# A change to a kernel

A Trainium2 kernel in raw Bass. Each change is traced through the code before it is run; then its result is given, and at the end why.

## The inputs

The reference program's inputs, by name, type and shape:

~~~text
x: float32 [32, 128, 128]
cond_512: float32 [32, 64]
itok_BxS_0_999: int32 [32, 128]
itok_BxS_0_4: int32 [32, 128]
cond_64: float32 [32, 64]
fside_Bx32_0: float32 [32, 32]
mask_BxS_ik0: int32 [32, 128]
L0_cond_k_aff_w: float32 [128, 64]
L0_cond_k_aff_b: float32 [128]
L0_cond_k_w: float32 [128, 128]
L0_cond_k_b: float32 [128]
L0_cond_o_aff_w: float32 [128, 64]
L0_cond_o_aff_b: float32 [128]
L0_cond_o_w: float32 [128, 128]
L0_cond_o_b: float32 [128]
L0_ffn_sim_matrix: float32 [128, 16]
L0_ffn_gates: float32 [16]
L0_ffn_q_proj: float32 [16, 128, 128]
L0_ffn_k_proj: float32 [16, 128, 128]
L0_ffn_v_proj: float32 [16, 128, 128]
L0_ffn_o_proj: float32 [16, 128, 128]
L1_cond_pw_g: float32 [125, 128]
L1_cond_pw_b: float32 [125, 128]
L1_cond_cp_g: float32 [5, 128]
L1_cond_cp_b: float32 [5, 128]
L1_cond_tm_g: float32 [5, 128]
L1_cond_tm_b: float32 [5, 128]
L1_cond_ms_g: float32 [3, 128]
L1_cond_ms_b: float32 [3, 128]
L1_cond_mem_W1: float32 [64, 128]
L1_cond_mem_b1: float32 [128]
L1_cond_mem_W2: float32 [128, 128]
L1_cond_mem_b2: float32 [128]
L1_cond_mem_g: float32 [128]
L1_cond_mem_be: float32 [128]
L1_cond_noi_W1: float32 [64, 128]
L1_cond_noi_b1: float32 [128]
L1_cond_noi_W2: float32 [128, 128]
L1_cond_noi_b2: float32 [128]
L1_cond_noi_g: float32 [128]
L1_cond_noi_be: float32 [128]
L1_cond_res_W1: float32 [32, 128]
L1_cond_res_b1: float32 [128]
L1_cond_res_W2: float32 [128, 128]
L1_cond_res_b2: float32 [128]
L1_cond_res_g: float32 [128]
L1_cond_res_be: float32 [128]
L1_cond_int_W1: float32 [768, 128]
L1_cond_int_b1: float32 [128]
L1_cond_int_W2: float32 [128, 128]
L1_cond_int_b2: float32 [128]
L1_cond_int_g: float32 [128]
L1_cond_int_be: float32 [128]
L1_cond_aw: float32 [6]
L1_ffn_router_w: float32 [8, 128]
L1_ffn_w_gate: float32 [8, 256, 128]
L1_ffn_w_up: float32 [8, 256, 128]
L1_ffn_w_down: float32 [8, 128, 256]
~~~

## The kernel

This version passes the check below. Parts that the changes do not touch are left out, as marked.

~~~python
from contextlib import ExitStack
import concourse.bass as bass
from concourse import mybir
F32 = mybir.dt.float32
F32R = mybir.dt.float32r
I32 = mybir.dt.int32
U32 = mybir.dt.uint32
ALU = mybir.AluOpType
ACT = mybir.ActivationFunctionType
AX = mybir.AxisListType.X
P = 128
NBATCH = 32
NTOK = NBATCH * P
TILES = 4
BLK = TILES * P
NBLK = NTOK // BLK
HEADS = 16
HD = P // HEADS
E0 = 16
E1 = 8
HID = 256
GROUP = NBLK // 2
EXPERT_ROWS = GROUP * BLK
MTILES = 2 * GROUP * BLK // P + E1 - 1
SORTED_ROWS = E1 * EXPERT_ROWS + (E1 - 1) * P
PAD_ROWS = 2 * MTILES * P
ROW = P + 2
XS_RING = 10
RES_RING = 8
RING = 3
QH = 4
LO = 32
# ... lines 33 to 38 left out
    def at(self, b, name):
        return self.sem, b * len(self.names) + self.place[name] + 1
    def up(self, b, name):
        self.n += 1
        assert self.at(b, name)[1] == self.n, (name, b, self.n)
        return self.sem, 1
class Once:
    def __init__(self, engine):
        self.engine, self.reached = engine, {}
    def wait_ge(self, sem, value):
        if value > self.reached.get(id(sem), 0):
            self.engine.wait_ge(sem, value)
            self.reached[id(sem)] = value
def view(ap, offset, dims):
    return bass.AP(ap.tensor, ap.offset + offset, [list(ap.ap[0])] + dims)
# ... lines 54 to 62 left out
def finish(*stages):
    while stages:
        stages = [stage for stage in stages if next(stage, False)]
def col(j):
    return slice(j * P, (j + 1) * P)
def tiles_of(ap):
    return ap.rearrange("p (t f) -> p t f", t=TILES)
def numbered(*stems):
    out = []
    for s in stems:
        out += [s] if isinstance(s, str) else [f"{s[0]}{k}" for k in range(s[1])]
# ... lines 74 to 80 stand in the diff
PROD = (-39, -35, -33, -32)
# ... lines 82 to 92 stand in the diff
    with ExitStack() as ctx:
        build(nc, ins, out, ctx)
def build(nc, ins, out, ctx):
    def semaphore(name):
        return ctx.enter_context(nc.semaphore(name))
    def signal(name, *steps):
        return Signal(semaphore(name), *steps)
    def whole(name, shape, dt=F32):
        return ctx.enter_context(nc.sbuf_tensor(name, shape, dt))[:]
# ... lines 102 to 104 left out
    def placed(where, layer, name, shape, dt=F32):
# ... lines 106 to 108 left out
        first = at_word.get((where, layer), 0)
# ... lines 110 to 113 left out
    def at(where, layer, name, shape, dt=F32):
        return placed(where, layer, name, shape, dt)[0]
    def several(n, where, layer, name, shape, dt=F32):
        return [at(where, layer, f"{name}{k}", shape, dt) for k in range(n)]
    bank = [ctx.enter_context(nc.psum_tensor(f"bank{k}", [P, 512], F32))[:] for k in range(8)]
    banks4 = [tiles_of(b) for b in bank]
    const = whole("const", [P, 272])
    ident, ones, iota = const[:, 0:128], const[:, 128:256], const[:, 256:272]
    sel_raw = whole("sel_raw", [LO + E0, E0])
    sel = whole("sel", [LO + E0, E0, P], F32R)
    x1 = whole("x1", [P, NBATCH, P])
    p0 = whole("p0", [P, 298])
    aw = whole("aw", [P, 6])
    p1 = whole("p1", [P, 1833])
    tabs_raw = whole("tabs_raw", [LO + 8, 3, P])
    idval = whole("idval", [LO + 8, 1])
    tok_ids = whole("tok_ids", [P, NBATCH], I32)
# ... lines 131 to 137 stand in the diff
    H, J, O = "heads", "projections", "outputs"
    wqkv = [at(J, 0, f"wqkv{h}", [P, E0, 3, P], F32R) for h in ("hi", "lo")]
    x0T = several(3, J, 0, "x0T", [P, BLK])
    lg = at(J, 0, "lg", [P, TILES, E0 + 1])
# ... lines 142 to 177 left out
    qT = several(3, O, 0, "qT", [P, BLK])
    pexp = at(O, 0, "pexp", [P, TILES, P])
    stage = [*qT, pexp.rearrange("p t s -> p (t s)")]
    v_tok = pexp
# ... lines 182 to 188 stand in the diff
    gates_rows, aw_rows, sim = p0[:, 260:276], p0[:, 276:282], p0[:, 282:298]
    demod = [norms[:, 0:32], norms[:, 32:64]]
    wff = at(J, 1, "wff", [P, E1, 2, 3 * HID], F32R)
    wff_byte = region[J]
    w_raw = nc.alloc_sbuf_tensor_at("w_raw", [P, E1, 2, 3 * HID], F32, offset=wff_byte)[:]
    W1 = p1[:, 0:768].rearrange("p (k o) -> p k o", k=6)
    W2, routerT, b2_rows = p1[:, 768:896], p1[:, 896:904], p1[:, 904:1032]
    mlp_W2 = [p1[:, 1032 + 128 * i:1160 + 128 * i] for i in range(3)]
    mlp_b2 = [p1[0:NBATCH, 1416 + 128 * i:1544 + 128 * i] for i in range(3)]
    pcol = {n: p1[:, 1800 + i:1801 + i] for i, n in enumerate(
# ... lines 199 to 201 left out
    upper, first_row, before_first = p2[:, 0:128], p2[:, 128:136], p2[:, 136:144]
# ... lines 203 to 209 left out
    mlp_o = at(H, 1, "mlp_o", [NBATCH, 3, P])
# ... lines 211 to 213 left out
    mlp_T = at(H, 1, "mlp_T", [P, 3, NBATCH])
    Wx = at(H, 1, "Wx", [P, P])
    base = at(H, 1, "base", [P, NBATCH])
    tabT = at(H, 1, "tabT", [P, 3, LO + 8])
    s1T, s1T_byte = placed(H, 1, "s1T", [P, BLK])
    tabs = [at(H, 1, "tabs_hl", [LO + 8, 4, P], F32R),
            nc.alloc_sbuf_tensor_at("tabs_tmp", [LO + 8, 4, P], F32R, offset=s1T_byte)[:]]
    bias_raw = at(H, 1, "bias_raw", [LO + 8, P])
    ids, ids_byte = zip(*(placed(H, 1, f"ids{k}", [LO + 8, BLK], I32) for k in range(2)))
    onehot = [nc.alloc_sbuf_tensor_at(f"onehot{k}", [LO + 8, BLK], F32R, offset=ids_byte[k])[:] for k in range(2)]
# ... lines 224 to 226 left out
    rstd = several(2, H, 1, "rstd", [P, 4, TILES])
    z1 = at(H, 1, "xn", [P, TILES, P])
    z2 = at(H, 1, "pn", [P, TILES, P])
    fT = several(3, H, 1, "fT", [P, BLK])
    gT = [fT[0], fT[1], at(H, 1, "gT", [P, BLK])]
    h2 = at(H, 1, "h2", [P, TILES, P])
    yT = at(H, 1, "yT", [P, BLK])
    yx = [at(H, 1, "yx0", [P, TILES, 2, ROW]), at(J, 1, "yx1", [P, TILES, 2, ROW])]
    rl = at(H, 1, "rl", [P, TILES, E1])
    top1 = at(H, 1, "top1", [P, TILES, 8])
    topi1 = at(H, 1, "topi1", [P, TILES, 8], U32)
# ... lines 238 to 244 stand in the diff
    pos = several(2, H, 1, "pos", [P, 2, TILES], U32)
    filled = at(H, 1, "filled", [P, E1])
    n_tiles = at(H, 1, "n_tiles", [1, E1], I32)
    tile_sum = at(H, 1, "tile_sum", [1, E1 + 1, E1])
# ... lines 249 to 264 left out
    sorted_rows = [nc.dram_tensor(f"sorted{k}", (SORTED_ROWS, ROW), F32, kind="Internal").ap() for k in range(2)]
    planes = nc.dram_tensor("planes", (PAD_ROWS + 2 * NTOK, P), F32, kind="Internal").ap()
    loaded = {n: semaphore("ld_" + n) for n in ("const", "p64", "p0", "sel", "x1", "p1", "tabs", "idval", "tok",
                                                "pm64", "pm32", "p2")}
# ... lines 269 to 274 left out
    rows_written = [semaphore(f"rows_written{k}") for k in range(NBLK)]
# ... lines 276 to 297 left out
    route_act = signal("route_act", "square", "exp", "hi", "wT")
    route_pe = signal("route_pe", "logits", "turned")
    route_dve = signal("route_dve", *numbered(
# ... lines 301 to 308 left out
    qk_ready = signal("qk_ready", "q", "k")
    attn_act = signal("attn_act", *numbered(("q", 3), ("p", 4), "pT", "vT", "hi"))
# ... lines 311 to 317 stand in the diff
                                            ("n", 9), ("z", 3), "base", ("t", 6), "bias", ("hi", 4),
                                            ("tmp", 4), ("lo", 4), "marks", "filled"))
    cond_act = signal("cond_act", *numbered(("h", 3), ("T", 3)))
    tab_zeroed = signal("tab_zeroed", "tabT")
    ff_hi, ff_lo_dve, ff_lo = signal("ff_hi", "w"), signal("ff_lo_dve", "w"), signal("ff_lo", "w")
    norm_dve = signal("norm_dve", *["n1" + n for n in NORM], *["n2" + n for n in NORM])
    norm_act = signal("norm_act", *numbered(("n1z", 4), ("n2z", 4)))
    pn_pool = signal("pn_pool", "scaled", "shifted")
    feat_pe = signal("feat_pe", "t1", "t2", "tab2", "tab1", "t0", "tab0", "mixed", "h2")
    feat_act = signal("feat_act", *numbered("f1", "f2", "f0", ("s", 4)))
# ... lines 328 to 334 stand in the diff
                                            "before", "places", "place", "filled", "pos"))
    weights_dve = signal("weights_dve", "w0", "w1")
    map_dve = signal("map_dve", "counts", "tiles", "reset", "sum", "first", "reached", "expert", "starts", "start",
# ... lines 338 to 355 left out
    def cond_due(g, offset, stage_of):
        return stage_of(COND_AT.index(g - offset)) if g - offset in COND_AT else iter(())
    def tile_at(g, offset):
        for group, first in enumerate(TILES_AT):
            if 0 <= g - offset - first < MTILES:
                return MTILES * group + g - offset - first
        return -1
# ... lines 363 to 370 stand in the diff
        return choice_bank(b)[:, 64 + E1 * first:64 + E1 * last]
    def z_used(n):
# ... lines 373 to 396 left out
    def _(e):
        w = Once(e)
        def turn(dst, src):
            return e.transpose(dst, src, ident)
# ... lines 401 to 436 left out
        def logits(b):
# ... lines 438 to 441 left out
            for j in range(TILES):
                e.matmul(bank[7][:, 32 * j:32 * j + E0], x0[:, col(j)], sn, start=True, stop=True)
                i = e.matmul(bank[7][:, 32 * j + E0:32 * j + E0 + 1], x0sq[:, col(j)], ones[:, 0:1], start=True,
                             stop=True)
            i.then_inc(*route_pe.up(b, "logits"))
        def weights_turned(b):
# ... lines 448 to 453 stand in the diff
        def spread(n):
            b, k = divmod(n, E0)
            w.wait_ge(*setup_dve.at(0, "sel"))
            w.wait_ge(*route_act.at(b, "wT"))
            if n >= 1:
                w.wait_ge(*z_made.at(n - 1, "z"))
            e.matmul(bank[3], sel[:, k, :], wT[b % 2], start=True, stop=True).then_inc(
# ... lines 461 to 471 left out
        def project_lo(n):
            k = n % E0
            w.wait_ge(*z_split.at(n, "z"))
            for i in range(3):
                ins_ = e.matmul(bank[i], wqkv[0][:, k, i, :], zl[n % RING], start=False, stop=k == E0 - 1)
                if k == E0 - 1 and i < 2:
                    ins_.then_inc(*qk_ready.up(n // E0, ("q", "k")[i]))
            ins_.then_inc(*projected.up(n, "z"))
        def scores(b):
# ... lines 481 to 486 stand in the diff
        def p_turned(b):
            w.wait_ge(*attn_act.at(b, "p3"))
# ... lines 489 to 501 left out
        def project_out(b, k):
            j, four = k // 4, k % 4
            es = slice(4 * four, 4 * four + 4)
            ob = bank[4 + k % 2]
            w.wait_ge(*weight_lo.at(len(w_parts) - 1, "w"))
            w.wait_ge(*attn_dve.at(b, "lo"))
            if b > 0 or k > 1:
                n = 16 * b + k - 2
                w.wait_ge(*out_act.at(n // 16, f"e{4 * (n % 16) + 3}"))
            hi, lo = oh[b % 2][:, col(j)], ol[b % 2][:, col(j)]
            e.matmul(ob, hi, wo[0][:, es, :], start=True, stop=False)
# ... lines 513 to 519 stand in the diff
                ins_ = e.matmul(bank[7][:, 32 * i:32 * i + 32], wt, s, start=True, stop=True)
            ins_.then_inc(*cond_pe.up(0, "first"))
        def cond_second():
            w.wait_ge(*cond_act.at(0, "h2"))
            for i in range(3):
                ins_ = e.matmul(bank[7][0:NBATCH, 128 * i:128 * i + 128], mlp_h[:, i, :], mlp_W2[i], start=True,
                                stop=True)
# ... lines 527 to 550 stand in the diff
            i.then_inc(*feat_pe.up(b, "t1"))
        def turned_2(b):
            w.wait_ge(*feat_act.at(b, "f1"))
            w.wait_ge(*out_dve.at(b, "whole3"))
# ... lines 555 to 557 left out
        def turned_0(b):
# ... lines 559 to 562 left out
            i.then_inc(*feat_pe.up(b, "t0"))
        def table(b, k):
            w.wait_ge(*cond_dve.at(0, "lo3"))
            w.wait_ge(*feat_dve.at(b, "onehot"))
# ... lines 567 to 602 stand in the diff
            i.then_inc(*y_pe.up(b, "router"))
# ... lines 604 to 618 stand in the diff
        def tile_turned(t):
            w.wait_ge(xs_loaded[t % XS_RING], 16 * (t // XS_RING + 1))
# ... lines 621 to 623 left out
            turn(bank[0][:, 0:P], xs[t % XS_RING][:, 0:P]).then_inc(*xs_turned.up(t, "t"))
# ... lines 625 to 668 left out
        for g in range(FIRST, END):
# ... lines 670 to 685 left out
                project_out(out_block, out_step)
            if 0 <= g < NZ0:
# ... lines 688 to 702 stand in the diff
                tile_turned(t)
# ... lines 704 to 710 left out
            if t >= 0:
# ... lines 712 to 719 stand in the diff
            cond_due(g, TAB, lambda b: table(b, 2))
# ... lines 721 to 727 stand in the diff
        def rsqrt(sig, r, name, x, a, y):
            e.tensor_scalar(y.bitcast(I32), x.bitcast(I32), -0.5, float(RSQRT_SEED), ALU.mult, ALU.add).then_inc(
# ... lines 730 to 872 left out
            e.tensor_tensor(R[1], across(iota, E0), bc(r[4], E0), ALU.is_equal).then_inc(*s.up(b, "first"))
            e.tensor_tensor(R[2], across(iota, E0), bc(r[5], E0), ALU.is_equal).then_inc(*s.up(b, "second"))
# ... lines 875 to 877 left out
            e.tensor_tensor(R[1], R[1], R[2], ALU.add).then_inc(*s.up(b, "both"))
# ... lines 879 to 916 left out
            e.tensor_scalar(sm[:, 1, :], sm[:, 0, :], -P ** -0.5, None, ALU.mult).then_inc(*attn_dve.up(b, "scale"))
# ... lines 918 to 926 left out
        def values_lo(b):
            w.wait_ge(*attn_act.at(b, "hi"))
            if b > 1:
                w.wait_ge(*out_pe.at(b - 2, "g15"))
            e.tensor_tensor(ol[b % 2], bank[6], oh[b % 2].bitcast(F32), ALU.subtract).then_inc(
# ... lines 932 to 947 stand in the diff
            for k in range(6):
                e.tensor_scalar(W1[:, k, :], W1[:, k, :], aw[:, k:k + 1], None, ALU.mult).then_inc(
                    *cond_dve.up(0, f"w{k}"))
        def cond_sum():
            w.wait_ge(*outs_pe.at(NBLK - 1, "outs"))
            w.wait_ge(*cond_dve.at(0, "w5"))
            e.tensor_tensor(Wx, W1[:, 2, :], W1[:, 3, :], ALU.add).then_inc(*cond_dve.up(0, "wx0"))
            w.wait_ge(*cond_dve.at(0, "wx0"))
            e.tensor_tensor(Wx, Wx, W1[:, 4, :], ALU.add).then_inc(*cond_dve.up(0, "wx"))
        def cond_norm():
# ... lines 958 to 969 left out
            e.tensor_scalar(mlp_var[:, 0, :], mlp_mv[:, :, 1], 1e-5, None, ALU.add).then_inc(*s.up(0, "eps"))
            w.wait_ge(*s.at(0, "eps"))
            rsqrt(s, 0, "n", mlp_var[:, 0, :], *(mlp_var[:, 1 + i, :] for i in range(2)))
            for i in range(3):
                e.tensor_scalar(mlp_o[:, i, :], mlp_o[:, i, :], mlp_mv[:, i, 0:1], mlp_var[:, 0, i:i + 1],
                                ALU.subtract, ALU.mult).then_inc(*s.up(0, f"z{i}"))
# ... lines 976 to 982 stand in the diff
                for o in (0, LO):
                    e.tensor_copy(tabT[:, k, o + at_:o + at_ + width], src).then_inc(*s.up(0, f"t{n}"))
                    n += 1
# ... lines 986 to 992 stand in the diff
            for k in range(4):
                e.tensor_copy(tabs[0][:, k, :], raws[k]).then_inc(*s.up(0, f"hi{k}"))
            for k in range(4):
                e.tensor_copy(tabs[1][:, k, :], raws[k]).then_inc(*s.up(0, f"tmp{k}"))
            w.wait_ge(*s.at(0, "tmp3"))
# ... lines 998 to 1005 stand in the diff
            w.wait_ge(*ff_hi.at(n, "w"))
            e.tensor_tensor(lo, raw, hi.bitcast(F32), ALU.subtract).then_inc(*ff_lo_dve.up(n // 2, "w"))
            yield True
        def norm(s, b, pre, src, sets):
            st, mv, nr = stats[sets], mean_var[sets], rstd[sets]
            v, a, y = (nr[:, i, :] for i in range(3))
            for j in range(TILES):
                e.bn_stats(st[:, j, :], src[:, j, :]).then_inc(*s.up(b, f"{pre}bn{j}"))
                yield True
            w.wait_ge(*s.at(b, f"{pre}bn3"))
            for j in range(TILES):
                e.bn_aggr(mv[:, j, :], st[:, j, :]).then_inc(*s.up(b, f"{pre}ag{j}"))
                yield True
            w.wait_ge(*s.at(b, f"{pre}ag3"))
            e.tensor_scalar(v, mv[:, :, 1], 1e-5, None, ALU.add).then_inc(*s.up(b, f"{pre}eps"))
            yield True
            w.wait_ge(*s.at(b, f"{pre}eps"))
            e.tensor_scalar(y.bitcast(I32), v.bitcast(I32), -0.5, float(RSQRT_SEED), ALU.mult, ALU.add).then_inc(
                *s.up(b, f"{pre}seed"))
            yield True
            w.wait_ge(*s.at(b, f"{pre}seed"))
            for k in range(3):
                e.scalar_tensor_tensor(out=a, in0=y, scalar=-0.5, in1=y, op0=ALU.mult, op1=ALU.mult).then_inc(
                    *s.up(b, f"{pre}a{k}"))
                yield True
                w.wait_ge(*s.at(b, f"{pre}a{k}"))
                e.tensor_tensor(a, a, v, ALU.mult).then_inc(*s.up(b, f"{pre}b{k}"))
                yield True
                w.wait_ge(*s.at(b, f"{pre}b{k}"))
                e.scalar_tensor_tensor(out=y, in0=a, scalar=1.5, in1=y, op0=ALU.add, op1=ALU.mult).then_inc(
                    *s.up(b, f"{pre}y{k}"))
                yield True
                w.wait_ge(*s.at(b, f"{pre}y{k}"))
            e.scalar_tensor_tensor(out=nr[:, 3, :], in0=mv[:, :, 0], scalar=-1.0, in1=y, op0=ALU.mult,
                                   op1=ALU.mult).then_inc(*s.up(b, f"{pre}shift"))
            yield True
# ... lines 1042 to 1057 left out
        def table_scaled(b, k):
# ... lines 1059 to 1061 left out
            if k == 2 and b > 0:
                w.wait_ge(*feat_pe.at(b - 1, "mixed"))
            if k == 1:
                w.wait_ge(*feat_dve.at(b, "g2"))
            e.tensor_tensor(gT[k], f, bank[7], ALU.mult).then_inc(*feat_dve.up(b, f"g{k}"))
            yield True
        def norm_out(b):
# ... lines 1069 to 1075 stand in the diff
            if b > 0:
                w.wait_ge(*s.at(b - 1, "filled"))
# ... lines 1078 to 1099 left out
            if b > 0:
                w.wait_ge(*y_pe.at(b - 1, "rank"))
            e.tensor_tensor(marks[:, 0:TILES, :], chosen[:, 0, :, :], chosen[:, 1, :, :], ALU.add).then_inc(
                *s.up(b, "marks"))
            yield True
        def choice_weights(b):
            s, to = weights_dve, yx[b % 2]
# ... lines 1107 to 1113 stand in the diff
            e.tensor_scalar(to[:, :, 1, P + 1], r1[:, 1, :], -0.5, 0.5, ALU.mult, ALU.add).then_inc(*s.up(b, "w1"))
            yield True
        def place(b):
            s = pick_dve
            w.wait_ge(*cond_dve.at(0, "filled"))
# ... lines 1119 to 1139 left out
            e.tensor_copy(pos[b % 2], pos_f).then_inc(*s.up(b, "pos"))
# ... lines 1141 to 1157 left out
            e.tensor_reduce(tile_first, tile_sum, AX, ALU.add).then_inc(*s.up(group, "first"))
# ... lines 1159 to 1224 left out
        for g in range(FIRST, END):
# ... lines 1226 to 1249 left out
            due(g, WEIGH, weigh)
            if g == AW:
# ... lines 1252 to 1262 stand in the diff
            choice, placing = cond_due(g, CHOOSE, choose), cond_due(g, PLACE, place)
            weave(tile_due(g, 0, tile_rest), (norm_3, 5), (norm_1, 5), (choice, 6))
# ... lines 1265 to 1271 stand in the diff
            for group in range(2):
                if g == COND_AT[GROUP * group + GROUP - 1] + PLACE:
                    finish(map_tiles(group))
# ... lines 1275 to 1283 left out
    def _(e):
# ... lines 1285 to 1410 left out
        def values_hi(b):
# ... lines 1412 to 1414 left out
            e.activation(oh[b % 2], bank[6], ACT.Copy).then_inc(*attn_act.up(b, "hi"))
        def weigh_out(b, k):
            j, four = k // 4, k % 4
            ob = bank[4 + k % 2]
# ... lines 1419 to 1429 stand in the diff
            w.wait_ge(loaded["p1"], 16)
            w.wait_ge(*outs_pe.at(NBLK - 1, "outs"))
            for i in range(3):
                e.activation(mlp_h[:, i, :], bank[7][:, 32 * i:32 * i + 32], ACT.Silu,
                             bias=pcol[f"b1_{i}"]).then_inc(*cond_act.up(0, f"h{i}"))
# ... lines 1435 to 1441 stand in the diff
            w.wait_ge(ff_loaded[n], 16)
            e.activation(hi, raw, ACT.Copy).then_inc(*ff_hi.up(n, "w"))
        def normalised_x(b):
# ... lines 1445 to 1448 left out
            for j in range(TILES):
                e.activation(z1[:, j, :], x1[:, TILES * b + j, :], ACT.Identity, scale=rstd[0][:, 2, j:j + 1],
                             bias=rstd[0][:, 3, j:j + 1]).then_inc(*norm_act.up(b, f"n1z{j}"))
        def normalised_pn(b):
            w.wait_ge(*norm_dve.at(b, "n2shift"))
            for j in range(TILES):
                e.activation(z2[:, j, :], z2[:, j, :], ACT.Identity, scale=rstd[0][:, 2, j:j + 1],
                             bias=rstd[0][:, 3, j:j + 1]).then_inc(*norm_act.up(b, f"n2z{j}"))
        def normalised_out(b):
            w.wait_ge(*norm3_dve.at(b, "shift"))
# ... lines 1459 to 1465 stand in the diff
            if b > 0:
                w.wait_ge(*feat_pe.at(b - 1, "mixed"))
            e.activation(fT[1], bank[7], ACT.Copy).then_inc(*feat_act.up(b, "f1"))
        def features_0(b):
            w.wait_ge(*feat_pe.at(b, "t0"))
            e.activation(fT[0], bank[7], ACT.Copy).then_inc(*feat_act.up(b, "f0"))
        def features_2(b):
            w.wait_ge(*feat_pe.at(b, "t2"))
            e.activation(fT[2], bank[7], ACT.Copy).then_inc(*feat_act.up(b, "f2"))
        def mlp_in(b):
            w.wait_ge(*cond_dve.at(0, "lo3"))
            w.wait_ge(*feat_pe.at(b, "mixed"))
            if b > 0:
                w.wait_ge(*feat_pe.at(b - 1, "h2"))
            for j in range(TILES):
                c = TILES * b + j
                e.activation(s1T[:, col(j)], bank[7][:, col(j)], ACT.Silu, bias=base[:, c:c + 1]).then_inc(
                    *feat_act.up(b, f"s{j}"))
        def y_out(b):
# ... lines 1485 to 1491 stand in the diff
            if b > 0:
                w.wait_ge(*weights_dve.at(b - 1, "w1"))
            e.activation(r1[:, 1, :], r1[:, 0, :], ACT.Tanh, scale=0.5).then_inc(*y_act.up(b, "tanh"))
        def rows_copied(b):
# ... lines 1496 to 1505 stand in the diff
                w.wait_ge(*gated.at(t - 2, "t"))
            e.activation(xh[t % 2], bank[0][:, 0:P], ACT.Copy).then_inc(*xs_hi.up(t, "t"))
# ... lines 1508 to 1517 left out
        def result(t):
# ... lines 1519 to 1521 left out
            e.activation(res[t % RES_RING], bank[4][:, 0:P], ACT.Copy, bias=0.0,
                         scale=xs[t % XS_RING][:, P + 1:P + 2]).then_inc(*weighed.up(t, "t"))
        setup()
        setup_exp()
        for g in range(FIRST, END):
# ... lines 1527 to 1544 left out
            due(g, MIRROR, mirror)
            due(g, EXP, exponents)
# ... lines 1547 to 1555 stand in the diff
            t = tile_at(g, 0)
            if t >= 0:
# ... lines 1558 to 1570 left out
            cond_due(g, Z1, normalised_x)
            cond_due(g, YT, y_out)
            cond_due(g, F1, features_1)
# ... lines 1574 to 1580 stand in the diff
        def weight(c):
            which, first, width = w_parts[c]
            hi, lo = (h[:, first:first + width] for h in w_flat[which])
            w.wait_ge(*weight_hi.at(c, "w"))
            e.tensor_tensor(lo, stage[c % 4][:, 0:width], hi.bitcast(F32), ALU.subtract).then_inc(
# ... lines 1586 to 1597 left out
                *z_split.up(n, "z"))
# ... lines 1599 to 1609 stand in the diff
        def pathway(b):
            w.wait_ge(*norm_act.at(b, "n1z3"))
            w.wait_ge(pw_loaded[b], 16 * TILES)
            if b > 0:
                w.wait_ge(*feat_pe.at(b - 1, "t0"))
            e.tensor_tensor(z2, z1, pw[:, :, 0:P], ALU.mult).then_inc(*pn_pool.up(b, "scaled"))
            w.wait_ge(*pn_pool.at(b, "scaled"))
            e.tensor_tensor(z2, z2, pw[:, :, P:2 * P], ALU.add).then_inc(*pn_pool.up(b, "shifted"))
        def rows(b):
# ... lines 1619 to 1638 stand in the diff
            e.tensor_tensor(lo, raw, hi.bitcast(F32), ALU.subtract).then_inc(*ff_lo.up(n // 2, "w"))
        def spread_results(t):
# ... lines 1641 to 1647 left out
        for g in range(FIRST, END):
# ... lines 1649 to 1653 left out
            if b >= 0:
                for n in (2 * k, 2 * k + 1):
                    if not av_on_dve(b, n):
# ... lines 1657 to 1671 stand in the diff
    def _(e):
        w = Once(e)
# ... lines 1674 to 1677 left out
        def load_weight(c):
            which, first, width = w_parts[c]
# ... lines 1680 to 1796 left out
    tabs = np.zeros((LO + 8, 3, P), np.float32)
# ... lines 1798 to 1836 left out
~~~

## The check

Each version is built for the chip and then run in the instruction-level simulator with its race detector on. The run must end, and the outputs must be finite and agree with the reference within bounds. A version can fail by a data race, a semaphore race, a deadlock, NaN or inf, wrong values, a read of memory that it has not written, or a refusal by the build. The simulator fills memory that was never written with NaN and refuses most reads of bytes that still belong to an earlier tile.

## Change 1, to the kernel above

~~~diff
--- before.py
+++ after.py
@@ -74,7 +74,8 @@
     return out
 NORM = ["bn0", "bn1", "bn2", "bn3", "ag0", "ag1", "ag2", "ag3", "eps", "seed",
         "a0", "b0", "y0", "a1", "b1", "y1", "a2", "b2", "y2", "shift"]
-OUT_STEPS = [step for j in range(TILES) for step in (f"r{2 * j}", f"half{j}", f"r{2 * j + 1}", f"whole{j}")]
+OUT_STEPS = [step for j in range(TILES) for step in (f"half{j}", f"whole{j}")]
+TERM_STEPS = [step for j in range(TILES) for step in [f"x{j}"] + [f"e{E0 * j + n}" for n in range(E0)]]
 XS, KEYS, TURNED, MIRROR, TOP, EXP, VALS, TOTAL, O_TURNED, OUTS, SQUARE, LOGITS = (
     -45, -42, -41, -30, -29, -28, -25, -20, -16, -15, -14, -13)
 UNIT, BEST, MASK, GATE_EXP, WEIGH, W_HI, SPLIT, WT = -12, -11, -10, -9, -8, -7, -6, -5
@@ -82,11 +83,11 @@
 SUM = (-37, -33, -32, -31)
 QT, SCORES, SOFT, PT, W_OUT, VT, PV, V_SPLIT, PROJ_OUT = 16, 17, 18, 19, 20, 20, 21, 22, 23
 WSPLIT = -40
-STATS1, Z1, PN, F1, F2, STATS2, TAB, Z2, F0, TAB0, MIX, H2, STATS3, Z3, YT, ROUTER, CHOOSE, RANK, PLACE, SORT = (
-    0, 1, 2, 2, 3, 4, 4, 5, 6, 7, 8, 9, 10, 11, 12, 13, 14, 15, 16, 17)
-COND_AT = (116, 124, 132, 140, 148, 157, 166, 175)
-AW, MLP, PARTS = 40, 108, 129
-TILES_AT = (161, 200)
+STATS1, Z1, PN, F1, F2, STATS2, TAB, Z2, F0, TAB0, MIX, H2, STATS3, Z3, YT, ROWS, COPIES, ROUTER, CHOOSE, RANK, PLACE, SORT = (
+    0, 1, 2, 2, 3, 4, 4, 5, 6, 7, 8, 9, 10, 11, 12, 13, 14, 15, 15, 16, 16, 18)
+COND_AT = (110, 118, 126, 134, 142, 150, 158, 166)
+AW, MLP, PARTS = 40, 100, 129
+TILES_AT = (156, 195)
 ADD_A, ADD_B = 14, MTILES + 4
 FIRST, END = XS, TILES_AT[1] + MTILES + 8
 def build_program(nc, ins, out):
@@ -131,7 +132,7 @@
     z = [whole(f"z{k}", [P, BLK]) for k in range(3)]
     zh = [whole(f"zh{k}", [P, BLK], F32R) for k in range(RING)]
     zl = [whole(f"zl{k}", [P, BLK], F32R) for k in range(RING)]
-    terms = [whole(f"terms{k}", [P, P, E0 // 2]) for k in range(2)]
+    terms = [whole(f"terms{k}", [P, P, E0 // 2 + 1]) for k in range(2)]
     wT = [whole(f"wT{k}", [LO + E0, BLK], F32R) for k in range(2)]
     style = whole("style", [P, 2, NBATCH])
     norms = whole("norms", [P, 80])
@@ -182,7 +183,6 @@
     oh = several(2, O, 0, "oh", [P, BLK], F32R)
     ol = several(2, O, 0, "ol", [P, BLK], F32R)
     sm = at(O, 0, "sm", [P, 4, TILES])
-    part = several(2, O, 0, "part", [P, P])
     w_out = several(2, O, 0, "w_out", [P, TILES, E0])
     kwT, owT = p0[:, 0:128], p0[:, 128:256]
     k_aff_b, k_b, o_aff_b, o_b = (p0[:, 256 + i:257 + i] for i in range(4))
@@ -238,7 +238,8 @@
     r1 = at(H, 1, "r1", [P, 2, TILES])
     pick = at(H, 1, "pick", [P, 2, TILES])
     chosen = at(H, 1, "chosen", [P, 2, TILES, E1])
-    marks = at(H, 1, "marks", [P, TILES + 1, E1])
+    marks = at(H, 1, "marks", [P, TILES + 1, E1], F32R)
+    upper_r, ones_r = several(2, H, 1, "tri", [P, P], F32R)
     before = at(H, 1, "before", [P, TILES, E1])
     places = at(H, 1, "places", [P, 2, TILES, E1])
     pos_f = at(H, 1, "pos_f", [P, 2, TILES])
@@ -311,7 +312,7 @@
     attn_pe = signal("attn_pe", "scores", "p_turned", "v_turned", "values")
     attn_dve = signal("attn_dve", "max", "scale", "inv", "w_out", "lo")
     out_pe = signal("out_pe", *numbered(("g", 16)))
-    out_act = signal("out_act", *numbered(("e", 64)))
+    out_act = signal("out_act", *TERM_STEPS)
     out_dve = signal("out_dve", *OUT_STEPS)
     cond_pe = signal("cond_pe", "first", "second", "turned", "base", "bias")
     cond_dve = signal("cond_dve", *numbered(("w", 6), "wx0", "wx", ("o", 3), ("bn", 3), ("ag", 3), "eps", "seed",
@@ -328,7 +329,7 @@
     feat_dve = signal("feat_dve", "onehot", "g2", "g1", "g0")
     norm3_dve = signal("norm3_dve", *NORM)
     norm3_act = signal("norm3_act", *numbered(("z", 4)))
-    y_pe = signal("y_pe", "turned", "router", "rows", "rank")
+    y_pe = signal("y_pe", "turned", "rows", "router", "rank")
     y_act = signal("y_act", "y", "first", "second", "tanh")
     rows_pool = signal("rows_pool", "dest")
     pick_dve = signal("pick_dve", *numbered("rl", ("top", 4), ("idx", 4), "diff", "pick", "chosen", "marks",
@@ -363,8 +364,12 @@
     def tile_due(g, offset, stage_of):
         t = tile_at(g, offset)
         return stage_of(t) if t >= 0 else iter(())
+    def mix_bank(b):
+        return bank[7] if b < 2 else bank[1] if b < 5 else bank[5]
+    def y_bank(b):
+        return bank[3 if b else 6]
     def choice_bank(b):
-        return bank[0][:, P:] if b < GROUP else bank[5]
+        return y_bank(b)
     def logits_of(b):
         return choice_bank(b)[:, 0:TILES * E1].rearrange("p (t n) -> p t n", t=TILES)
     def ranks_of(b, first, last):
@@ -448,6 +453,8 @@
             w.wait_ge(*route_dve.at(b, "lo"))
             if b + 2 < NBLK:
                 w.wait_ge(*keys_act.at(b + 2, "kd1"))
+            elif b == NBLK - 1:
+                w.wait_ge(*cond_dve.at(0, "o2"))
             for j in range(TILES):
                 i = turn(bank[7][0:LO + E0, col(j)], whl[b % 2][:, j, :])
             i.then_inc(*route_pe.up(b, "turned"))
@@ -481,6 +488,10 @@
             w.wait_ge(*attn_act.at(b, "q2"))
             if b > 0:
                 w.wait_ge(*attn_dve.at(b - 1, "lo"))
+            if b == NBLK - 2:
+                w.wait_ge(*cond_dve.at(0, "bias"))
+            elif b == NBLK - 1:
+                w.wait_ge(*pick_dve.at(0, "filled"))
             for j in range(TILES):
                 i = e.matmul(bank[6][:, col(j)], qT[0][:, col(j)], qT[1][:, col(j)], start=True, stop=True)
             i.then_inc(*attn_pe.up(b, "scores"))
@@ -513,7 +524,7 @@
             e.matmul(ob, hi, wo[1][:, es, :], start=False, stop=False)
             e.matmul(ob, lo, wo[0][:, es, :], start=False, stop=True).then_inc(*out_pe.up(b, f"g{k}"))
         def cond_first():
-            w.wait_ge(*route_act.at(NBLK - 1, "wT"))
+            w.wait_ge(*route_dve.at(NBLK - 1, "lg"))
             w.wait_ge(loaded["pm64"], 16)
             w.wait_ge(loaded["pm32"], 16)
             for i, (wt, s) in enumerate(cond_in):
@@ -527,24 +538,25 @@
             ins_.then_inc(*cond_pe.up(0, "second"))
         def cond_turned():
             w.wait_ge(*cond_dve.at(0, "z2"))
+            w.wait_ge(*attn_dve.at(NBLK - 3, "lo"))
             for i in range(3):
-                ins_ = e.transpose(bank[7][:, 32 * i:32 * i + 32], mlp_o[:, i, :], ident[0:NBATCH, 0:NBATCH])
+                ins_ = e.transpose(bank[6][:, 32 * i:32 * i + 32], mlp_o[:, i, :], ident[0:NBATCH, 0:NBATCH])
             ins_.then_inc(*cond_pe.up(0, "turned"))
         def cond_base():
             w.wait_ge(*cond_act.at(0, "T2"))
             for i in range(3):
-                ins_ = e.matmul(bank[7][:, 0:NBATCH], W1[:, 2 + i, :], mlp_T[:, i, :], start=i == 0, stop=i == 2)
+                ins_ = e.matmul(bank[6][:, 0:NBATCH], W1[:, 2 + i, :], mlp_T[:, i, :], start=i == 0, stop=i == 2)
             ins_.then_inc(*cond_pe.up(0, "base"))
         def cond_bias():
             w.wait_ge(*cond_dve.at(0, "t5"))
             for k, i in enumerate((0, 1, 5)):
-                ins_ = e.matmul(bank[7][0:LO + 8, 128:256], tabT[:, k, :], W1[:, i, :], start=k == 0, stop=k == 2)
+                ins_ = e.matmul(bank[6][0:LO + 8, 128:256], tabT[:, k, :], W1[:, i, :], start=k == 0, stop=k == 2)
             ins_.then_inc(*cond_pe.up(0, "bias"))
         def turned_1(b):
             if b > 0:
                 w.wait_ge(*feat_act.at(b - 1, "s3"))
             else:
-                w.wait_ge(*cond_dve.at(0, "bias"))
+                w.wait_ge(*route_act.at(NBLK - 1, "wT"))
             w.wait_ge(*norm_act.at(b, "n1z3"))
             for j in range(TILES):
                 i = turn(bank[7][:, col(j)], z1[:, j, :])
@@ -567,36 +579,62 @@
             w.wait_ge(*{2: feat_act.at(b, "f2"), 1: feat_dve.at(b, "g2"), 0: feat_act.at(b, "f0")}[k])
             e.matmul(bank[7], tabs[0][:, k, :], onehot[b % 2], start=True, stop=True).then_inc(
                 *feat_pe.up(b, f"tab{k}"))
-        def mix(b):
+        def mix_begin(b):
+            if b == 2:
+                w.wait_ge(*attn_act.at(NBLK - 1, "q1"))
+            elif b == 5:
+                w.wait_ge(*out_act.at(NBLK - 1, "e63"))
+            elif b > 0:
+                w.wait_ge(*feat_act.at(b - 1, "s3"))
+            w.wait_ge(*cond_dve.at(0, "lo3"))
+            w.wait_ge(*feat_dve.at(b, "onehot"))
+            e.matmul(mix_bank(b), tabs[0][:, 3, :], onehot[b % 2], start=True, stop=False)
+        def mix_x(b):
+            w.wait_ge(*cond_dve.at(0, "wx"))
+            w.wait_ge(*feat_act.at(b, "f2"))
+            e.matmul(mix_bank(b), Wx, fT[2], start=False, stop=False)
+        def mix_scale(b):
+            w.wait_ge(*feat_dve.at(b, "g2"))
+            e.matmul(mix_bank(b), W1[:, 5, :], gT[2], start=False, stop=False)
+        def mix_time(b):
+            w.wait_ge(*feat_dve.at(b, "g1"))
+            e.matmul(mix_bank(b), W1[:, 1, :], gT[1], start=False, stop=False)
+        def mix_end(b):
             w.wait_ge(*feat_dve.at(b, "g0"))
-            e.matmul(bank[7], tabs[0][:, 3, :], onehot[b % 2], start=True, stop=False)
-            e.matmul(bank[7], Wx, fT[2], start=False, stop=False)
-            e.matmul(bank[7], W1[:, 5, :], gT[2], start=False, stop=False)
-            e.matmul(bank[7], W1[:, 1, :], gT[1], start=False, stop=False)
-            e.matmul(bank[7], W1[:, 0, :], gT[0], start=False, stop=True).then_inc(*feat_pe.up(b, "mixed"))
+            e.matmul(mix_bank(b), W1[:, 0, :], gT[0], start=False, stop=True).then_inc(*feat_pe.up(b, "mixed"))
+        def mix_due(g):
+            for b, first in enumerate(COND_AT):
+                k = g - first
+                if k == (MIX if b < 2 else F2):
+                    mix_begin(b)
+                if k == (MIX if b < 2 else F2 + 1):
+                    mix_x(b)
+                if k == (MIX if b < 2 else F0):
+                    mix_scale(b)
+                if k == (MIX if b < 2 else TAB0):
+                    mix_time(b)
+                if k == MIX:
+                    mix_end(b)
         def second(b):
             if b > 0:
-                w.wait_ge(*y_act.at(b - 1, "second"))
+                w.wait_ge(*pick_dve.at(b - 1, "filled"))
             else:
+                w.wait_ge(*attn_dve.at(NBLK - 2, "lo"))
+            if b == 1:
                 w.wait_ge(*z_made.at(NZ0 - 1, "z"))
-            e.matmul(banks4[3], ones[0:1, :], b2_rows[0:1, :].unsqueeze(1).broadcast_to([1, TILES, P]), start=True,
+            e.matmul(tiles_of(y_bank(b)), ones[0:1, :], b2_rows[0:1, :].unsqueeze(1).broadcast_to([1, TILES, P]), start=True,
                      stop=False)
             w.wait_ge(*feat_act.at(b, "s3"))
             for j in range(TILES):
-                i = e.matmul(bank[3][:, col(j)], s1T[:, col(j)], W2, start=False, stop=j == TILES - 1)
+                i = e.matmul(y_bank(b)[:, col(j)], s1T[:, col(j)], W2, start=False, stop=j == TILES - 1)
             i.then_inc(*feat_pe.up(b, "h2"))
         def y_turned(b):
             w.wait_ge(*norm3_act.at(b, "z3"))
             for j in range(TILES):
-                i = turn(bank[3][:, col(j)], h2[:, j, :])
+                i = turn(y_bank(b)[:, col(j)], h2[:, j, :])
             i.then_inc(*y_pe.up(b, "turned"))
         def router(b):
-            if b == 0:
-                w.wait_ge(*attn_act.at(NBLK - 1, "q0"))
-            else:
-                w.wait_ge(*pick_dve.at(b - 1, "filled"))
-            if b == GROUP:
-                w.wait_ge(*out_act.at(NBLK - 1, "e63"))
+            w.wait_ge(*y_act.at(b, "second"))
             w.wait_ge(*y_act.at(b, "y"))
             for j in range(TILES):
                 i = e.matmul(choice_bank(b)[:, E1 * j:E1 * (j + 1)], yT[:, col(j)], routerT, start=True, stop=True)
@@ -604,15 +642,15 @@
         def rows_turned(b):
             w.wait_ge(*y_act.at(b, "y"))
             for j in range(TILES):
-                i = turn(bank[3][:, col(j)], yT[:, col(j)])
+                i = turn(y_bank(b)[:, col(j)], yT[:, col(j)])
             i.then_inc(*y_pe.up(b, "rows"))
         def rank(b):
             w.wait_ge(loaded["p2"], 16)
             w.wait_ge(*cond_dve.at(0, "marks"))
             w.wait_ge(*pick_dve.at(b, "marks"))
-            e.matmul(ranks_of(b, 0, TILES + 1), upper, marks, start=True, stop=False)
-            for j in range(TILES):
-                i = e.matmul(ranks_of(b, j + 1, TILES + 1), ones,
+            e.matmul(ranks_of(b, 0, TILES + 1), upper_r, marks, start=True, stop=False)
+            for j in range(TILES):
+                i = e.matmul(ranks_of(b, j + 1, TILES + 1), ones_r,
                              marks[:, j, :].unsqueeze(1).broadcast_to([P, TILES - j, E1]), start=False,
                              stop=j == TILES - 1)
             i.then_inc(*y_pe.up(b, "rank"))
@@ -688,15 +726,15 @@
                 project_lo(g)
             if 0 <= g + 4 < NZ0:
                 spread(g + 4)
-            if g == MLP:
+            if g == MLP + 1:
                 cond_first()
-            if g == MLP + 2:
+            if g == MLP + 3:
                 cond_second()
-            if g == MLP + 5:
+            if g == MLP + 6:
                 cond_turned()
-            if g == MLP + 6:
+            if g == MLP + 7:
                 cond_base()
-            if g == MLP + 8:
+            if g == MLP + 9:
                 cond_bias()
             t = tile_at(g, 0)
             if t >= 0:
@@ -712,8 +750,8 @@
                 tile_down(t)
             cond_due(g, H2, second)
             cond_due(g, YT, y_turned)
+            cond_due(g, ROWS, rows_turned)
             cond_due(g, ROUTER, router)
-            cond_due(g, ROUTER, rows_turned)
             cond_due(g, RANK, rank)
             cond_due(g, F1, turned_1)
             cond_due(g, F2, turned_2)
@@ -721,7 +759,7 @@
             cond_due(g, TAB + 1, lambda b: table(b, 1))
             cond_due(g, F0, turned_0)
             cond_due(g, TAB0, lambda b: table(b, 0))
-            cond_due(g, MIX, mix)
+            mix_due(g)
     @block.vector
     def _(e):
         w = Once(e)
@@ -932,16 +970,14 @@
                 *attn_dve.up(b, "lo"))
         def add_out(b, i):
             j, half = i // 2, i % 2
-            x_j = x1[:, TILES * b + j, :]
-            w.wait_ge(loaded["x1"], 16)
             w.wait_ge(*out_act.at(b, f"e{8 * i + 7}"))
-            if b > 0 or i > 1:
-                w.wait_ge(*out_dve.at(*((b, ("half", "whole")[half] + str(j - 1)) if j else
-                                        (b - 1, ("half3", "whole3")[half]))))
-            e.tensor_reduce(part[half], terms[half], AX, ALU.add).then_inc(*out_dve.up(b, f"r{i}"))
-            w.wait_ge(*out_dve.at(b, f"r{i}"))
-            e.tensor_tensor(x_j, x_j, part[half], ALU.add).then_inc(
-                *out_dve.up(b, ("half", "whole")[half] + str(j)))
+            if half == 0:
+                if j > 0 or b > 0:
+                    w.wait_ge(*(out_dve.at(b, f"whole{j - 1}") if j else out_dve.at(b - 1, "whole3")))
+                e.tensor_reduce(terms[1][:, :, E0 // 2], terms[0], AX, ALU.add).then_inc(*out_dve.up(b, f"half{j}"))
+            else:
+                w.wait_ge(*out_dve.at(b, f"half{j}"))
+                e.tensor_reduce(x1[:, TILES * b + j, :], terms[1], AX, ALU.add).then_inc(*out_dve.up(b, f"whole{j}"))
         def cond_weights():
             w.wait_ge(loaded["p1"], 16)
             w.wait_ge(*setup_dve.at(0, "aw"))
@@ -976,7 +1012,7 @@
         def cond_base():
             s = cond_dve
             w.wait_ge(*cond_pe.at(0, "base"))
-            e.tensor_scalar(base, bank[7][:, 0:NBATCH], pcol["int_b1"], None, ALU.add).then_inc(*s.up(0, "base"))
+            e.tensor_scalar(base, bank[6][:, 0:NBATCH], pcol["int_b1"], None, ALU.add).then_inc(*s.up(0, "base"))
             w.wait_ge(*tab_zeroed.at(0, "tabT"))
             n = 0
             for k, (src, at_, width) in enumerate(((cp_bT, 0, 5), (tm_bT, 0, 5), (ms_bT, 5, 3))):
@@ -986,7 +1022,7 @@
         def cond_tables():
             s = cond_dve
             w.wait_ge(*cond_pe.at(0, "bias"))
-            e.tensor_copy(bias_raw, bank[7][0:LO + 8, 128:256]).then_inc(*s.up(0, "bias"))
+            e.tensor_copy(bias_raw, bank[6][0:LO + 8, 128:256]).then_inc(*s.up(0, "bias"))
             w.wait_ge(*s.at(0, "bias"))
             w.wait_ge(loaded["tabs"], 16)
             raws = [tabs_raw[:, k, :] for k in range(3)] + [bias_raw]
@@ -998,8 +1034,10 @@
             for k in range(4):
                 e.tensor_tensor(tabs[0][LO:LO + 8, k, :], raws[k][LO:LO + 8, :],
                                 tabs[1][LO:LO + 8, k, :].bitcast(F32), ALU.subtract).then_inc(*s.up(0, f"lo{k}"))
-            e.memset(marks, 0.0).then_inc(*s.up(0, "marks"))
             w.wait_ge(loaded["p2"], 16)
+            e.tensor_copy(ones_r, ones)
+            e.tensor_copy(upper_r, upper)
+            e.tensor_scalar(marks[:, TILES, :], iota[:, 0:E1], 0.0, None, ALU.mult).then_inc(*s.up(0, "marks"))
             e.tensor_copy(filled, first_row).then_inc(*s.up(0, "filled"))
         def split_part(n):
             raw, hi, lo = part1(n)
@@ -1069,7 +1107,7 @@
             w.wait_ge(*feat_pe.at(b, "h2"))
             if b > 0:
                 w.wait_ge(*norm3_act.at(b - 1, "z3"))
-            yield from norm(norm3_dve, b, "", banks4[3], 1)
+            yield from norm(norm3_dve, b, "", tiles_of(y_bank(b)), 1)
         def choose(b):
             s = pick_dve
             w.wait_ge(*y_pe.at(b, "router"))
@@ -1107,7 +1145,7 @@
             w.wait_ge(*y_act.at(b, "tanh"))
             if b > 1:
                 w.wait_ge(rows_written[b - 2], 16 * 2 * TILES)
-            else:
+            elif b == 1:
                 w.wait_ge(*projected.at(NZ0 - 1, "z"))
             e.tensor_scalar(to[:, :, 0, P + 1], r1[:, 1, :], 0.5, 0.5, ALU.mult, ALU.add).then_inc(*s.up(b, "w0"))
             yield True
@@ -1252,11 +1290,11 @@
                 cond_weights()
             if g == MLP + 1:
                 cond_sum()
-            if g == MLP + 3:
+            if g == MLP + 4:
                 cond_norm()
-            if g == MLP + 7:
+            if g == MLP + 8:
                 cond_base()
-            if g == MLP + 9:
+            if g == MLP + 10:
                 cond_tables()
             norm_3, norm_2, norm_1 = cond_due(g, STATS3, norm_out), cond_due(g, STATS2, norm_pn), cond_due(
                 g, STATS1, norm_x)
@@ -1265,7 +1303,7 @@
             weave(tile_due(g, 0, tile_dest), (norm_3, 2), (norm_1, 2), (choice, 2))
             weave(tile_due(g, 1, hide), (norm_3, 5), (norm_1, 5), (norm_2, 5), (choice, 6), (placing, 2))
             weave(tile_due(g, 2, hidden_rest), (norm_3, 5), (norm_1, 5), (norm_2, 5), (choice, 6), (placing, 2))
-            finish(placing, choice, norm_3, norm_2, norm_1, cond_due(g, PLACE, choice_weights))
+            finish(norm_3, norm_2, norm_1, choice, cond_due(g, PLACE + 1, choice_weights), placing)
             finish(cond_due(g, F1, one_hot), cond_due(g, TAB, lambda b: table_scaled(b, 2)),
                    cond_due(g, TAB + 1, lambda b: table_scaled(b, 1)),
                    cond_due(g, TAB0, lambda b: table_scaled(b, 0)))
@@ -1419,11 +1457,15 @@
             w.wait_ge(*attn_dve.at(b, "w_out"))
             if b > 0 or k > 3:
                 n = 8 * b + k // 2 - 2
-                w.wait_ge(*out_dve.at(n // 8, f"r{n % 8}"))
+                w.wait_ge(*out_dve.at(n // 8, ("half", "whole")[n % 2] + str(n % 8 // 2)))
+            if four == 0:
+                w.wait_ge(loaded["x1"], 16)
+                e.activation(terms[0][:, :, E0 // 2], x1[:, TILES * b + j, :], ACT.Copy).then_inc(
+                    *out_act.up(b, f"x{j}"))
             w.wait_ge(*out_pe.at(b, f"g{k}"))
             for i in range(4):
                 n = 4 * four + i
-                e.activation(view(terms[four // 2], n % 8, [[E0 // 2, P]]), ob[:, col(i)], ACT.Copy, bias=0.0,
+                e.activation(terms[four // 2][:, :, n % 8], ob[:, col(i)], ACT.Copy, bias=0.0,
                              scale=w_out[b % 2][:, j, n:n + 1]).then_inc(*out_act.up(b, f"e{4 * k + i}"))
         def cond_hidden():
             w.wait_ge(*cond_pe.at(0, "first"))
@@ -1435,7 +1477,7 @@
         def cond_copied():
             w.wait_ge(*cond_pe.at(0, "turned"))
             for i in range(3):
-                e.activation(mlp_T[:, i, :], bank[7][:, 32 * i:32 * i + 32], ACT.Identity, scale=pcol[f"g_{i}"],
+                e.activation(mlp_T[:, i, :], bank[6][:, 32 * i:32 * i + 32], ACT.Identity, scale=pcol[f"g_{i}"],
                              bias=pcol[f"be_{i}"]).then_inc(*cond_act.up(0, f"T{i}"))
         def weight1(n):
             raw, hi, _ = part1(n)
@@ -1459,7 +1501,7 @@
             if b > 0:
                 w.wait_ge(*y_pe.at(b - 1, "turned"))
             for j in range(TILES):
-                e.activation(h2[:, j, :], bank[3][:, col(j)], ACT.Identity, scale=rstd[1][:, 2, j:j + 1],
+                e.activation(h2[:, j, :], y_bank(b)[:, col(j)], ACT.Identity, scale=rstd[1][:, 2, j:j + 1],
                              bias=rstd[1][:, 3, j:j + 1]).then_inc(*norm3_act.up(b, f"z{j}"))
         def features_1(b):
             w.wait_ge(*feat_pe.at(b, "t1"))
@@ -1485,7 +1527,7 @@
             w.wait_ge(*y_pe.at(b, "turned"))
             if b > 0:
                 w.wait_ge(*y_pe.at(b - 1, "rows"))
-            e.activation(yT, bank[3], ACT.Identity, scale=pcol["int_g"], bias=pcol["int_be"]).then_inc(
+            e.activation(yT, y_bank(b), ACT.Identity, scale=pcol["int_g"], bias=pcol["int_be"]).then_inc(
                 *y_act.up(b, "y"))
         def choice_tanh(b):
             w.wait_ge(*pick_dve.at(b, "diff"))
@@ -1496,10 +1538,10 @@
             w.wait_ge(*y_pe.at(b, "rows"))
             if b > 1:
                 w.wait_ge(rows_written[b - 2], 16 * 2 * TILES)
-            else:
+            elif b == 1:
                 w.wait_ge(*projected.at(NZ0 - 1, "z"))
             for k, step in enumerate(("first", "second")):
-                e.activation(yx[b % 2][:, :, k, 0:P], banks4[3], ACT.Copy).then_inc(*y_act.up(b, step))
+                e.activation(yx[b % 2][:, :, k, 0:P], tiles_of(y_bank(b)), ACT.Copy).then_inc(*y_act.up(b, step))
         def tile_rounded(t):
             w.wait_ge(*xs_turned.at(t, "t"))
             if t > 1:
@@ -1547,9 +1589,9 @@
             b, k = block_at(g, PROJ_OUT, 16)
             if b >= 0:
                 weigh_out(b, k)
-            if g == MLP + 1:
+            if g == MLP + 2:
                 cond_hidden()
-            if g == MLP + 5:
+            if g == MLP + 6:
                 cond_copied()
             if 0 <= g - PARTS < E1:
                 weight1(g - PARTS)
@@ -1574,7 +1616,7 @@
             cond_due(g, F2, features_2)
             cond_due(g, F0, features_0)
             cond_due(g, MIX, mlp_in)
-            cond_due(g, ROUTER, rows_copied)
+            cond_due(g, COPIES, rows_copied)
     @block.gpsimd
     def _(e):
         w = Once(e)
@@ -1599,11 +1641,11 @@
         def tables_zeroed():
             w.wait_ge(*outs_pe.at(NBLK - 1, "outs"))
             e.memset(tabT, 0.0).then_inc(*tab_zeroed.up(0, "tabT"))
-        def fetch(b):
+        def fetch(b, half):
             w.wait_ge(loaded["tok"], 16)
             if b > 0:
                 w.wait_ge(*pn_pool.at(b - 1, "shifted"))
-            for j in range(TILES):
+            for j in (2 * half, 2 * half + 1):
                 c = TILES * b + j
                 e.indirect_dma_start(pw[:, j, :], None, ins["pw"], bass.IndirectOffsetOnAxis(
                     ap=tok_ids[:, c:c + 1].bitcast(U32), axis=0)).then_inc(pw_loaded[b], 16)
@@ -1619,20 +1661,19 @@
             w.wait_ge(loaded["p2"], 16)
             if b > 1:
                 w.wait_ge(rows_written[b - 2], 16 * 2 * TILES)
-            else:
+            elif b == 1:
                 w.wait_ge(*projected.at(NZ0 - 1, "z"))
             e.tensor_copy(yx[b % 2][:, :, :, P], dest_rows[:, 2 * TILES * b:2 * TILES * (b + 1)].rearrange(
                 "p (t k) -> p t k", k=2)).then_inc(*rows_pool.up(b, "dest"))
-        def sort(b):
+        def sort(b, j):
             w.wait_ge(rows_zeroed[b // GROUP], 16)
             w.wait_ge(*rows_pool.at(b, "dest"))
             w.wait_ge(*y_act.at(b, "second"))
             w.wait_ge(*pick_dve.at(b, "pos"))
             w.wait_ge(*weights_dve.at(b, "w1"))
-            for j in range(TILES):
-                for k in range(2):
-                    e.indirect_dma_start(sorted_rows[b // GROUP], bass.IndirectOffsetOnAxis(
-                        ap=pos[b % 2][:, k, j:j + 1], axis=0), yx[b % 2][:, j, k, :], None).then_inc(rows_written[b], 16)
+            for k in range(2):
+                e.indirect_dma_start(sorted_rows[b // GROUP], bass.IndirectOffsetOnAxis(
+                    ap=pos[b % 2][:, k, j:j + 1], axis=0), yx[b % 2][:, j, k, :], None).then_inc(rows_written[b], 16)
         def split_part(n):
             raw, hi, lo = part1(n)
             w.wait_ge(*ff_hi.at(n, "w"))
@@ -1657,15 +1698,18 @@
                         av_product(b, n)
             if g == MLP:
                 tables_zeroed()
-                fetch(0)
+                fetch(0, 0)
+                fetch(0, 1)
+            cond_due(g, PN, pathway)
+            cond_due(g, CHOOSE, rows)
+            for j in range(TILES):
+                cond_due(g, SORT + j, lambda b: sort(b, j))
+            for half in range(2):
+                if g - PN - 1 - half in COND_AT[:-1]:
+                    fetch(COND_AT.index(g - PN - 1 - half) + 1, half)
             t = tile_at(g, 4)
             if t >= 0:
                 spread_results(t)
-            cond_due(g, PN, pathway)
-            cond_due(g, CHOOSE, rows)
-            cond_due(g, SORT, sort)
-            if g - PN - 1 in COND_AT[:-1]:
-                fetch(COND_AT.index(g - PN - 1) + 1)
             if 0 <= g - PARTS < E1 and (g - PARTS) % 2 == 1:
                 split_part(g - PARTS)
     @block.sync
~~~

### Trace

1. Hunks in order.
   - Step lists: `OUT_STEPS` loses its `r` steps. `TERM_STEPS` adds `x{j}` to `out_act`. The `COND_AT` spacing becomes a uniform 8, starting at 110, with MLP 100 and tiles at 156/195. ROWS=13, COPIES=14, ROUTER=CHOOSE=15, RANK=PLACE=16, SORT=18.
   - Buffers: `terms` gets a ninth slot and `part` goes. `marks` becomes F32R, and `upper_r`, `ones_r` are added in region H.
   - Banks: `mix_bank` (7, then 1, then 5) and `y_bank` (6 for b=0, else 3) are new. `choice_bank` becomes `y_bank`. The conditioning MLP's later products move from bank 7 to bank 6.
   - PE: waits change in `weights_turned`, `scores`, `cond_first` and `turned_1`. `mix` is split into five parts. `second`, `y_turned`, `router`, `rows_turned` and `rank` use the new banks.
   - DVE: `add_out`, `cond_tables`, `norm_out` and the finish order change.
   - ACT: `weigh_out`, `cond_copied`, `normalised_out`, `y_out` and `rows_copied` change.
   - Pool: `fetch` goes by halves, `sort` by token tile.

2. Output terms. At four = 0, ACT writes `x{j}` into `terms[0][:, :, 8]`, after the wait on `loaded["x1"]`. DVE reduces nine slots of `terms[0]` into `terms[1][:, :, 8]`, then nine slots of `terms[1]` into x1. Is every slot protected? At b=0, k=4: n=0, so the wait is `half0`; at k=6, n=1, `whole0`. At b=1, k=0: n=6, `half3` of block 0. The half write over `terms[1]` slot 8 waits for the previous `whole`, and `whole` waits for `half`. `e{8i+7}` comes after `x{j}` in `TERM_STEPS`, so one wait covers both. The last trip, j=3, uses `e55` and `e63`, which exist. Closed.

3. Bank 6 on loan to conditioning. `cond_turned` at 106 waits `attn_dve.at(5, "lo")`, issued by DVE at 80+22=102. The bias is read at 110, and `scores(6)` at 96+17=113 waits for `"bias"`. `second(0)` at 119 waits `attn_dve.at(6, "lo")`, DVE at 118. `scores(7)` at 129 waits `pick_dve.at(0, "filled")`, DVE at 126. Each producer sits in an earlier step. Closed.

4. Bank 7 before feature work. `cond_first` at 101 waits for `lg` of block 7, whose logits are due at 99. `weights_turned(7)` at 107 waits for `o2`, issued at 104. `turned_1(0)` at 112 waits for wT of block 7. Closed.

5. yT reuse. `y_pe` now counts rows before router, and `y_out(b)` waits only for rows of b-1. Can it overwrite yT under `router(b-1)`? `y_out` also waits `y_pe.at(b, "turned")`, value 4b+1, above router's 4(b-1)+3 on the same semaphore. Closed. `router(b)` shares the bank with the rows copies and waits for `"second"`, so those readers are finished. `second(b+1)` waits for `filled`, after rank is consumed.

6. Same-step waits. `choose` now needs `router` of the same g and `place` needs `rank` of the same g, while DVE weaves both among tile stages. At g=157, `choose(4)` overlaps the tiles. PE issues `router` after `tile_down(t)`, so a deadlock would need a PE tile stage ahead of it that waits on DVE work of that same g behind `choose`. `weave` and those PE offsets are left out; the printed lines do not show a cycle.

7. F32R rank operands. `ones_r` and `upper_r` are filled by DVE copies with F32R outputs, followed by the `marks` instruction that increments. The copies carry no increment. The Trainium skill gives VectorE a strict FIFO queue, and a later DVE op normally starts only after the pipe drains, though it warns that the drain is not a data-visibility fence. Here the reader is PE, and it waits on the completion of an instruction behind them. Marks are 0, 1 or 2, so values are exact. A missed edge is possible but weak.

8. yx0 without the `projected` wait. yx0 lies in H and only yx1 lies in J, where wqkv lives; b == 1 keeps the wait. yx0 is written around g=124 to 127, downstream of conditioning work that waits for the last `outs`. Closed.

9. Mix producers. For b=2, `mix_begin` runs at 126+3=129 and waits `attn_act.at(7, "q1")`. It starts a group in bank 1; `mix_x`, `mix_scale`, `mix_time` and `mix_end` add to it with `start=False`, and `mixed` is raised at 134. For b=5 the bank is 5, after `e63` of block 7. Operand waits are `lo3`, `onehot`, `wx`, `f2`, `g2`, `g1`, `g0`; all have owners.

10. Mix consumer. Does the reader follow the bank? `mlp_in` stands in the kernel and no hunk touches it: `e.activation(s1T[:, col(j)], bank[7][:, col(j)], ACT.Silu, bias=base[:, c:c + 1])`. The ACT hunks before and after it cover `normalised_out` to the head of `features_1`, and then `y_out`. For b=0 and 1, `mix_bank` is bank 7, so it reads the right sum. For b=2 the sum is in bank 1, but ACT reads bank 7.

11. What bank 7 holds then. At offset 7, `table(2, 0)` overwrites it with `tabs[0][:, 0, :]` against the one-hot, `start=True`. DVE reads that for `g0`, and `mix_end` waits for `g0`. So after `mixed`, bank 7 still holds the finite table-0 product. Is the stray read a race? The PE write precedes `mixed` in PE's in-order matmuls; DVE's read precedes `mixed` through `g0`; the next PE write, `turned_1(3)`, waits `feat_act.at(2, "s3")`. The read is ordered on both sides and the bytes are written, so it is no race, NaN or unwritten read.

12. Effect. s1T for blocks 2 to 7 becomes silu(table-0 value + base) in place of silu(full mix + base). That feeds `second`, the norm, the router and the expert rows, so 24 of 32 batches change, including expert choices. Nothing downstream reads bank 1 or 5 for the mix. Since `mix_begin(b)` waits only on s3 of b-1, the sequence still advances and ends.

13. Forecast. The certain fault is the stale bank in `mlp_in`, met from block 2 on every schedule. Same-step weaving and the unsignalled copies are only possibilities. The run should end with finite outputs far from the reference.

Verdict before the run: it gives wrong values (chance of passing: 4 in 100).

### Result

The version failed with a data race.

~~~text
PsumBankConflict: PSUM bank conflict (core 0): PE WRITE(bank7) and the earlier DVE READ(bank7) both use PSUM bank 7, partitions 0-31, and nothing orders them: the earlier instruction is DVE instruction #939 and engine PE is only synchronized with DVE instructions through #938.
Prior Instruction I-10305 : DVE TensorTensor wait:S[feat_pe]>=14 out=[dt.float32@fT0_l1_136_set:[[512, 128], [1, 512]]] in=[dt.float32@fT0_l1_136_set:[[512, 128], [1, 512]], dt.float32@bank7_set:[[512, 128], [1, 512]]] op=AluOpType.mult  update:S[feat_dve]++1
Current Instruction I-2822 :  PE Matmult out=[dt.float32@bank7_set:[[512, 128], [1, 512]]] in=[dt.float32r@onehot1_126_set:[[512, 40], [1, 512]], dt.float32r@tabs_hl_l1_120_set+384:[[512, 40], [1, 128]]] start_tensor_calc=True stop_tensor_calc=False tile_size=(64, 128) tile_position=(0, 0) 
~~~

## Trying a fix

The message pairs a DVE read and a PE write of bank 7. `feat_pe` has eight steps a block, so the read's wait for 14 is block 1's `tab0`: this multiply makes `g0`. The PE operands, `onehot1` and `tabs_hl` at 384 (plane 3), name `mix_begin(1)`. The old `mix` waited for `g0` before its first matmul; the split moved that wait to `mix_end`, while blocks 0 and 1 still open their sum in bank 7. `onehot`, `lo3` and the previous `s3` do not cover the read. `mix_begin` therefore needs `g0` for b below 2; waiting in a later part would leave the start unprotected. Banks 1 and 5 need no such wait. Separately, step 10's stale reader is real: `mlp_in` must read `mix_bank(b)`.

~~~diff
--- before.py
+++ after.py
@@ -589,4 +589,6 @@
             w.wait_ge(*cond_dve.at(0, "lo3"))
             w.wait_ge(*feat_dve.at(b, "onehot"))
+            if b < 2:
+                w.wait_ge(*feat_dve.at(b, "g0"))
             e.matmul(mix_bank(b), tabs[0][:, 3, :], onehot[b % 2], start=True, stop=False)
         def mix_x(b):
@@ -1522,5 +1524,5 @@
             for j in range(TILES):
                 c = TILES * b + j
-                e.activation(s1T[:, col(j)], bank[7][:, col(j)], ACT.Silu, bias=base[:, c:c + 1]).then_inc(
+                e.activation(s1T[:, col(j)], mix_bank(b)[:, col(j)], ACT.Silu, bias=base[:, c:c + 1]).then_inc(
                     *feat_act.up(b, f"s{j}"))
         def y_out(b):
~~~

The wait for `g0` puts block 0's and 1's first mix write after the DVE read. `mix_end` awaits the same value in that step, so no new cycle appears. With `mix_bank(b)`, blocks 2 to 7 read their own sums, and `s3` guards reuse of banks 1 and 5. Remaining risks are left-out users of those banks and same-step waits among the tile stages, which the first fault could have hidden. Chance of passing: 80 in 100.

The patched version passed the check.

The pass confirms that both hunks together satisfy the check; the patched version was not run on a chip. The `g0` wait cures the race by ordering the read of bank 7 before the write. It leaves the schedule of the change in place: blocks 0 and 1 still mix whole at `MIX`, and later blocks keep the split. No run tested the `mlp_in` hunk alone, and none showed the stale read's wrong values.

## Why change 1 failed

Two engines that use one PSUM bank in the same quadrant of 32 partitions need an order between them, reads included. Before the change, `w.wait_ge(*feat_dve.at(b, "g0"))` stood ahead of all five matmuls of `mix`, so the table product had been read out before any of them wrote. Block 0's `mix_begin` lacks that wait too; the print does not settle why it was not reported first.

The second rule is that a reader must follow its producer's bank: a semaphore orders `mlp_in` after the mix but does not choose the bytes that it reads.

A chip is exposed too: the Trainium skill's PSUM page says that a TensorE write meeting a VectorE read in one bank and quadrant raises `PSUM_COLLISION`, and that the reader mostly gets wrong data. The failing version was not run there.

The trace in hindsight. Step 9 left a gap. It ran `mix_begin` only for b = 2 and b = 5, and closed with "all have owners": it checked who makes the operands, not who still reads the destination. Blocks 0 and 1, the only ones mixing in bank 7, were never traced through `mix_begin`; step 10 took their sum as right without asking whether bank 7 had been read out first. The wait moved from above the opening `start=True` matmul, set beside `bank[7]` in `table_scaled`, shows the gap. Step 11 asked exactly this about bank 7, but only for block 2, where the mix is elsewhere.

Step 10's fault is real by the code, and the patched version reads `mix_bank(b)`. Its wrong values were never reached, because the race at block 1 comes first. So step 13's forecast that the run ends, with finite but wrong outputs, was false. Step 12 also misstates `mix_begin`: blocks 0, 2 and 5 do not wait for s3 of the block before. Step 7's unsignalled copies stand unchanged in the patched version, which the simulator accepts; that settles nothing for a chip.

To carry over. When the waits of one accumulation are divided among its matmuls, check that some wait still orders the opening matmul after the bank's last reader, in every branch that picks the bank.
